# Latent-stage weight loads from a host-tiled layout, and the first up-projection weights and rotary table prefetched before the attention block

A Trainium2 kernel in raw Bass for eight cores, reviewed for correctness before it was run.

## The reference

~~~python
import numpy as np
import jax
import jax.numpy as jnp
def _softmax(x, axis=-1):
    return jax.nn.softmax(x, axis=axis)
def _gelu(x):
    return jax.nn.gelu(x, approximate=True)
def _silu(x):
    return jax.nn.silu(x)
def _sigmoid(x):
    return jax.nn.sigmoid(x)
def _layernorm(x, axis=-1, eps=1e-5):
    m = jnp.mean(x, axis=axis, keepdims=True)
    v = jnp.var(x, axis=axis, keepdims=True)
    return (x - m) / jnp.sqrt(v + eps)
def _scatter_add(tgt, idx, src, axis=0):
    return tgt.at[idx].add(src)
def _segment_sum(src, seg, n):
    return jax.ops.segment_sum(src, seg, n)
kernel_name = 'mk_seq_preln_d1_jaxref_2048_c3ff24'
def setup_inputs(seed: int = 0):
    np.random.seed(seed)
    _w = jnp.asarray
    def _L0_attn_setup():
        import jax, jax.numpy as jnp
        import numpy as np
        EPS = 1e-06
        N_HEADS = 16
        D_NOPE = 128
        D_ROPE = 64
        def rmsnorm(x, g):
            xf = x.astype(jnp.float32)
            n = xf * jax.lax.rsqrt(jnp.mean(xf * xf, axis=-1, keepdims=True) + EPS)
            return n.astype(x.dtype) * g
        def rope(x):
            S, D = (x.shape[-2], x.shape[-1])
            freqs = 1.0 / 10000.0 ** (jnp.arange(0, D, 2, dtype=jnp.float32) / D)
            ang = jnp.arange(S, dtype=jnp.float32)[:, None] * freqs
            ang = jnp.repeat(ang, 2, axis=-1)
            cos, sin = (jnp.cos(ang), jnp.sin(ang))
            x2 = x.reshape(*x.shape[:-1], D // 2, 2)
            xr = jnp.stack([-x2[..., 1], x2[..., 0]], axis=-1).reshape(x.shape)
            return x * cos + xr * sin
        key = jax.random.key(seed)
        ks = jax.random.split(key, 9)
        def w(k, shape):
            return jax.random.normal(k, shape, dtype=jnp.float32) * shape[0] ** (-0.5)
        return {'x': jax.random.normal(ks[0], (2, 2048, 2048), dtype=jnp.float32), 'w_dq': w(ks[1], (2048, 512)), 'g_q': jnp.ones((512,), dtype=jnp.float32), 'w_uq': w(ks[2], (512, 3072)), 'w_dkv': w(ks[3], (2048, 512)), 'g_kv': jnp.ones((512,), dtype=jnp.float32), 'w_ukrope': w(ks[4], (2048, 64)), 'w_uv': w(ks[5], (512, 2048)), 'w_uknope': w(ks[6], (512, 2048)), 'w_o': w(ks[7], (2048, 2048))}
    _L0_attn_in = _L0_attn_setup()
    def _L0_ffn_setup():
        import jax, jax.numpy as jnp
        import numpy as np
        EPS = 1e-08
        def _quantize(w):
            gamma = jnp.mean(jnp.abs(w))
            return jnp.clip(jnp.round(w / (gamma + EPS)), -1.0, 1.0)
        def _bitlinear(x, w):
            return jnp.matmul(x, _quantize(w).T)
        key = jax.random.key(seed)
        k1, k2, k3, k4 = jax.random.split(key, 4)
        d, h = (2048, 5632)
        x = jax.random.normal(k1, (4, 2048, d), dtype=jnp.float32)
        w1 = jax.random.normal(k2, (h, d), dtype=jnp.float32)
        w2 = jax.random.normal(k3, (h, d), dtype=jnp.float32)
        w3 = jax.random.normal(k4, (d, h), dtype=jnp.float32)
        return {'x': x, 'w1': w1, 'w2': w2, 'w3': w3}
    _L0_ffn_in = _L0_ffn_setup()
    _d = {
        "L0_attn_x": _L0_attn_in["x"],
        "L0_attn_w_dq": _L0_attn_in["w_dq"],
        "L0_attn_g_q": _L0_attn_in["g_q"],
        "L0_attn_w_uq": _L0_attn_in["w_uq"],
        "L0_attn_w_dkv": _L0_attn_in["w_dkv"],
        "L0_attn_g_kv": _L0_attn_in["g_kv"],
        "L0_attn_w_ukrope": _L0_attn_in["w_ukrope"],
        "L0_attn_w_uv": _L0_attn_in["w_uv"],
        "L0_attn_w_uknope": _L0_attn_in["w_uknope"],
        "L0_attn_w_o": _L0_attn_in["w_o"],
        "L0_ffn_w1": _L0_ffn_in["w1"],
        "L0_ffn_w2": _L0_ffn_in["w2"],
        "L0_ffn_w3": _L0_ffn_in["w3"],
    }
    _x0 = _d["L0_attn_x"]
    _d["L0_attn_x"] = jax.random.normal(jax.random.fold_in(jax.random.key(seed), 1), (8, 2048, 2048), dtype=_x0.dtype)
    del _x0
    return _d
def reference(L0_attn_x, L0_attn_w_dq, L0_attn_g_q, L0_attn_w_uq, L0_attn_w_dkv, L0_attn_g_kv, L0_attn_w_ukrope, L0_attn_w_uv, L0_attn_w_uknope, L0_attn_w_o, L0_ffn_w1, L0_ffn_w2, L0_ffn_w3):
    def _L0_attn_ref(x, w_dq, g_q, w_uq, w_dkv, g_kv, w_ukrope, w_uv, w_uknope, w_o):
        import jax, jax.numpy as jnp
        import numpy as np
        EPS = 1e-06
        N_HEADS = 16
        D_NOPE = 128
        D_ROPE = 64
        def rmsnorm(x, g):
            xf = x.astype(jnp.float32)
            n = xf * jax.lax.rsqrt(jnp.mean(xf * xf, axis=-1, keepdims=True) + EPS)
            return n.astype(x.dtype) * g
        def rope(x):
            S, D = (x.shape[-2], x.shape[-1])
            freqs = 1.0 / 10000.0 ** (jnp.arange(0, D, 2, dtype=jnp.float32) / D)
            ang = jnp.arange(S, dtype=jnp.float32)[:, None] * freqs
            ang = jnp.repeat(ang, 2, axis=-1)
            cos, sin = (jnp.cos(ang), jnp.sin(ang))
            x2 = x.reshape(*x.shape[:-1], D // 2, 2)
            xr = jnp.stack([-x2[..., 1], x2[..., 0]], axis=-1).reshape(x.shape)
            return x * cos + xr * sin
        B, S, _ = x.shape
        H, Dn, Dr = (N_HEADS, D_NOPE, D_ROPE)
        kv = rmsnorm(x @ w_dkv, g_kv)
        k_nope = (kv @ w_uknope).reshape(B, S, H, Dn).transpose(0, 2, 1, 3)
        v = (kv @ w_uv).reshape(B, S, H, Dn).transpose(0, 2, 1, 3)
        k_rope = rope(x @ w_ukrope)
        q = rmsnorm(x @ w_dq, g_q) @ w_uq
        q = q.reshape(B, S, H, Dn + Dr).transpose(0, 2, 1, 3)
        q_nope, q_rope = (q[..., :Dn], rope(q[..., Dn:]))
        scale = 1.0 / jnp.sqrt(jnp.float32(Dn + Dr))
        scores = jnp.einsum('bhqd,bhkd->bhqk', q_nope, k_nope)
        scores = scores + jnp.einsum('bhqd,bkd->bhqk', q_rope, k_rope)
        scores = scores * scale
        causal = jnp.tril(jnp.ones((S, S), dtype=bool))
        scores = jnp.where(causal, scores, -jnp.inf)
        attn = jax.nn.softmax(scores, axis=-1)
        out = jnp.einsum('bhqk,bhkd->bhqd', attn, v)
        out = out.transpose(0, 2, 1, 3).reshape(B, S, H * Dn)
        return out @ w_o
    def _L0_ffn_ref(x, w1, w2, w3):
        import jax, jax.numpy as jnp
        import numpy as np
        EPS = 1e-08
        def _quantize(w):
            gamma = jnp.mean(jnp.abs(w))
            return jnp.clip(jnp.round(w / (gamma + EPS)), -1.0, 1.0)
        def _bitlinear(x, w):
            return jnp.matmul(x, _quantize(w).T)
        x1 = _bitlinear(x, w1)
        x2 = _bitlinear(x, w2)
        hidden = jax.nn.sigmoid(x1) * x2
        return _bitlinear(hidden, w3)
    x = L0_attn_x
    x = x + _L0_attn_ref(_layernorm(x, axis=-1), L0_attn_w_dq, L0_attn_g_q, L0_attn_w_uq, L0_attn_w_dkv, L0_attn_g_kv, L0_attn_w_ukrope, L0_attn_w_uv, L0_attn_w_uknope, L0_attn_w_o)
    x = x + _L0_ffn_ref(_layernorm(x, axis=-1), L0_ffn_w1, L0_ffn_w2, L0_ffn_w3)
    return x
~~~

## The kernel before

This version passed the check below.

Parts that the change does not touch are left out, as marked.

~~~python
from contextlib import ExitStack
import numpy as np
import ml_dtypes
import concourse.bass as bass
import concourse.mybir as mybir
from concourse.bass_utils import run_bass_kernel_spmd
F32 = mybir.dt.float32
BF16 = mybir.dt.bfloat16
AF = mybir.ActivationFunctionType
OP = mybir.AluOpType
AX = mybir.AxisListType
S, D, H, DN, DR, DQ, DKV, HD = 2048, 2048, 16, 128, 64, 512, 512, 5632
NT, KC, HC = S // 128, D // 128, HD // 128
NEG_MASK = -30000.0
QSCALE = 1.0 / float(np.sqrt(np.float64(192.0)))
N_CORES = 8
GPRE, GW, WROW = 4, 1536, HD * D // 128
GTILES = [(m, c, min(GW, WROW - c)) for m in range(2) for c in range(0, WROW, GW)]
GTILES += [(2, j * GW, GW) for j in range(GPRE + 128 - len(GTILES))]
WTILES = [(2, c, min(2048, WROW - c)) for c in range(GTILES[-1][1] + GW, WROW, 2048)]
GAM_OFFS = [0, 59, 118, len(GTILES) + len(WTILES)]
def w_flat(w):
    return w.ap().rearrange("(p r) d -> p (r d)", p=128)
DEBUG_TAPS = ()
_CACHE = {}
class DSem:
    def __init__(self, nc, name, nway=2):
        self.n = nway
        self.h = [nc.alloc_semaphore(name=name + str(i)) for i in range(nway)]
# ... lines 30 to 34 left out
def _fill_of(p):
    h, i = divmod(p, 8)
    if i in (2, 3):
        return ("rope", h // 4 + 1, 2 * (h % 4) + i - 6) if h % 4 >= 2 and h < 12 else None
    if i < 6:
        return ("qn" if i < 2 else "kn", h + 1, i % 2) if h < H - 1 else None
    return ("v", h // 2 + 1, 2 * (h % 2) + i - 6) if h < H - 2 else None
class Fills:
    def __init__(self):
        self.seq = ([("rope", 0, 0), ("qn", 0, 0), ("qn", 0, 1), ("rope", 0, 1), ("kn", 0, 0), ("kn", 0, 1),
                     ("rope", 0, 2), ("v", 0, 0), ("v", 0, 1), ("rope", 0, 3), ("v", 0, 2), ("v", 0, 3)])
        self.npre = len(self.seq)
        self.at = {}
        for p in range(NP8):
            f = _fill_of(p)
            if f is not None:
                self.at[p] = len(self.seq)
                self.seq.append(f)
        self.act, self.dve, self.pos = [], [], {}
        a = v = 0
        for k, f in enumerate(self.seq):
            a, v = a + (f[0] != "rope"), v + (f[0] == "rope")
            self.act.append(a)
            self.dve.append(v)
            self.pos[f] = k
FL = Fills()
def _batches(p, big):
# ... lines 62 to 65 left out
    for q in range(p):
        n += len(_batches(q, False)) + len(_batches(q, True))
    return n + (len(_batches(p, False)) if big else 0)
def build(debug_taps=()):
    nc = bass.Bass("TRN2", target_bir_lowering=False)
    x_hbm = nc.dram_tensor("x", [S, D], F32, kind="ExternalInput")
    wdq_hbm = nc.dram_tensor("w_dq", [D, DQ], F32, kind="ExternalInput")
    gq_hbm = nc.dram_tensor("g_q", [1, DQ], F32, kind="ExternalInput")
    wuqn_hbm = nc.dram_tensor("w_uqn", [H, 128, 512], F32, kind="ExternalInput")
    wuqr_hbm = nc.dram_tensor("w_uqr", [4, 128, 1024], F32, kind="ExternalInput")
    wdkv_hbm = nc.dram_tensor("w_dkv", [D, DKV], F32, kind="ExternalInput")
    gkv_hbm = nc.dram_tensor("g_kv", [1, DKV], F32, kind="ExternalInput")
    wukr_hbm = nc.dram_tensor("w_ukr_p", [D, DR], F32, kind="ExternalInput")
    wuv_hbm = nc.dram_tensor("w_uv", [H // 2, 128, 1024], F32, kind="ExternalInput")
    wukn_hbm = nc.dram_tensor("w_ukn", [H, 128, 512], F32, kind="ExternalInput")
    wo_hbm = nc.dram_tensor("w_o", [D, D], F32, kind="ExternalInput")
    w_hbm = [nc.dram_tensor(n, [HD, D], F32, kind="ExternalInput")
             for n in ("w1_p", "w2_p", "w3_p")]
    idn_hbm = nc.dram_tensor("idn", [128, 128], BF16, kind="ExternalInput")
    mask_hbm = nc.dram_tensor("maskd", [128, 128], BF16, kind="ExternalInput")
    ktab_hbm = nc.dram_tensor("k_tab", [128, NT * 64], F32, kind="ExternalInput")
    qtab_hbm = nc.dram_tensor("q_tab", [4, 128, 1024], F32, kind="ExternalInput")
    y_hbm = nc.dram_tensor("y", [S, D], F32, kind="ExternalOutput")
    xnew_hbm = nc.dram_tensor("x_new", [S, D], F32, kind="Internal")
    wt_hbm = [nc.dram_tensor(n, [HC, 128, D], BF16, kind="Internal")
              for n in ("w1qT", "w2qT", "w3qT")]
    taps = {}
    def sem(name):
        return nc.alloc_semaphore(name=name)
    def tap_block(name, src_ap):
        pass
    BB = nc.alloc_sbuf_tensor("BB", [128, NT * 2048], BF16)
    BB3 = BB[:, :].rearrange("p (a b) -> p a b", b=2048)
    idn_sb = nc.alloc_sbuf_tensor("idn_sb", [128, 128], BF16)
    mask_sb = nc.alloc_sbuf_tensor("mask_sb", [128, 128], BF16)
    ones_sb = nc.alloc_sbuf_tensor("ones_sb", [128, 128], BF16)
    gpart = nc.alloc_sbuf_tensor("gpart", [128, GAM_OFFS[3]], F32)
    cst = nc.alloc_sbuf_tensor("cst", [128, 4], F32)
    tcol = nc.alloc_sbuf_tensor("tcol", [128, 8], F32)
    s_wo = [sem(f"s_wo{i}") for i in range(4)]
    with ExitStack() as ctx:
        def sb(n, sh, dt):
            return ctx.enter_context(nc.sbuf_tensor(n, sh, dt))
        QB3 = sb("QB", [128, 4, 2048], BF16)
        KV3 = sb("KV", [128, 4, 2048], BF16)
        KR = sb("KR", [128, 2048], BF16)
        _emit_latents(nc, BB3, QB3, KV3, KR, idn_sb, mask_sb, ones_sb, cst, x_hbm, wdq_hbm,
                      wdkv_hbm, wukr_hbm, gq_hbm, gkv_hbm, ktab_hbm, idn_hbm, mask_hbm)
        qn = sb("qn", [128, 2, 2048], BF16)
        kn = sb("kn", [128, 2, 2048], BF16)
        qr = sb("qr", [128, 2, 2048], BF16)
        v = [sb(f"v{i}", [128, 16, 256], BF16) for i in range(2)]
        epr = sb("epr", [128, 2048], BF16)
        opr = sb("opr", [128, 2048], BF16)
        rt1 = sb("rt1", [128, 2, 512], F32)
        rt2 = sb("rt2", [128, 2, 512], F32)
        tab = sb("tab", [128, 2, 512], F32)
        P_b = sb("Pb", [128, 2, 2048], BF16)
        PT_b = sb("PTb", [128, 16, 256], BF16)
        gba = sb("gba", [128, 2, GW], F32)
        wo = [t[:, :, :].rearrange("p a b -> p (a b)").bitcast(BF16) for t in (tab, rt1, rt2)]
        wo += [epr[:, :], opr[:, :]]
        wo += [v[0][:, 8 * i:8 * i + 8, :].rearrange("p a b -> p (a b)") for i in range(2)]
        wo += [QB3[:, i, :] for i in range(4)] + [KV3[:, i, :] for i in range(4)] + [qr[:, 0, :]]
        _emit_attention(nc, BB3, QB3, KV3, KR, idn_sb, mask_sb, ones_sb, gpart, wuqn_hbm, wuqr_hbm, wukn_hbm,
                        wuv_hbm, qtab_hbm, w_hbm, qn, kn, qr, v, epr, opr, rt1, rt2, tab, P_b, PT_b, gba,
                        wo, s_wo, wo_hbm)
        xs = [t[:, :, :].rearrange("p a b -> p (a b)").bitcast(F32) for t in (P_b, PT_b, v[1])]
        xh = [kn[:, i, :] for i in range(2)]
        gw = [gba[:, :, :].rearrange("p a b -> p (a b)")[:, 0:2048],
              qn[:, :, :].rearrange("p a b -> p (a b)").bitcast(F32)]
        _emit_out(nc, BB3, wo, s_wo, xs, xh, gw, gpart, tcol, cst, idn_sb, x_hbm, xnew_hbm, w_hbm)
    dump = nc.alloc_sbuf_tensor("dump", [128, 2048], F32)
    _emit_ffn(nc, BB3, dump, tcol, w_hbm, wt_hbm, xnew_hbm, y_hbm)
    return nc, taps
LA = 6
def _emit_latents(nc, BB3, QB3, KV3, KR, idn_sb, mask_sb, ones_sb, cst, x_hbm, wdq_hbm, wdkv_hbm,
                  wukr_hbm, gq_hbm, gkv_hbm, ktab_hbm, idn_hbm, mask_hbm):
    def sem(name):
        return nc.alloc_semaphore(name="a_" + name)
    s_cq, s_ck = [sem(f"cq{c}") for c in range(4)], [sem(f"ck{c}") for c in range(4)]
    s_cr, s_cg, s_ci, s_cm, s_mem = sem("cr"), sem("cg"), sem("ci"), sem("cm"), sem("mem")
    s_x = DSem(nc, "a_x", 3)
    s_st, s_sd, s_nb, s_xh = sem("st"), sem("sd"), sem("nb"), sem("xh")
    s_tx, s_ea, s_ev = sem("tx"), sem("ea"), sem("ev")
    s_q, s_k, s_r = sem("q"), sem("k"), sem("r")
    s_sq, s_sk = sem("sq"), sem("sk")
    s_lat, s_tl, s_el = sem("lat"), sem("tl"), sem("el")
    with ExitStack() as ctx:
        def sb(n, sh, dt):
            return ctx.enter_context(nc.sbuf_tensor("a_" + n, sh, dt))
        def ps(n, sh, dt=F32):
            return ctx.enter_context(nc.psum_tensor("a_" + n, sh, dt))
        wdq = sb("wdq", [128, KC, 512], BF16)
        wdkv = sb("wdkv", [128, KC, 512], BF16)
        wukr = sb("wukr", [128, KC, 64], BF16)
        g_rep = sb("g_rep", [128, 1024], F32)
        ktab = sb("ktab", [128, NT, 2, 32], F32)
# ... lines 164 to 183 left out
        with nc.Block("latents") as blk:
            @blk.sync
            def _(e):
                e.dma_start(idn_sb[:, :], idn_hbm.ap()).then_inc(s_ci, 16)
                for ti in range(NT):
                    if ti >= 3:
                        e.wait_ge(s_xh, ti - 2)
                    s_x.i(e.dma_start(xs[ti % 3][:, :],
                                      x_hbm.ap()[ti * 128:(ti + 1) * 128, :]), ti)
                    if ti == 2:
                        e.dma_start(g_rep[:, 0:512],
                                    gq_hbm.ap().partition_broadcast(128)).then_inc(s_cg, 16)
                        e.dma_start(g_rep[:, 512:1024],
                                    gkv_hbm.ap().partition_broadcast(128)).then_inc(s_cg, 16)
                        e.dma_start(ktab[:, :, :, :],
                                    ktab_hbm.ap().rearrange("p (t c j) -> p t c j", c=2, j=32)
                                    ).then_inc(s_cg, 16)
                e.dma_start(mask_sb[:, :], mask_hbm.ap()).then_inc(s_cm, 16)
                e.wait_ge(s_cm, 16)
            @blk.gpsimd
            def _(e):
                for c in range(4):
                    e.dma_start(wdq[:, 4 * c:4 * c + 4, :],
                                wdq_hbm.ap()[512 * c:512 * c + 512, :]
                                .rearrange("(k p) j -> p k j", p=128)).then_inc(s_cq[c], 16)
                for c in range(4):
                    e.dma_start(wdkv[:, 4 * c:4 * c + 4, :],
                                wdkv_hbm.ap()[512 * c:512 * c + 512, :]
                                .rearrange("(k p) j -> p k j", p=128)).then_inc(s_ck[c], 16)
                e.dma_start(wukr[:, :, :],
                            wukr_hbm.ap().rearrange("(k p) j -> p k j", p=128)).then_inc(s_cr, 16)
            @blk.vector
            def _(e):
                def stats(ti):
                    s_x.w(e, ti)
                    for c in range(4):
                        e.bn_stats(st6[ti % 2][:, c, :], xs[ti % 3][:, c * 512:(c + 1) * 512])
# ... lines 221 to 233 left out
                def rms(ti, kind):
# ... lines 235 to 237 left out
                    if ti >= 2:
                        e.wait_ge(s_tl, 2 * ti - 2)
                    e.drain()
                    src = ps_k if kind else ps_q[ti % 2]
                    e.scalar_tensor_tensor(lat[ti % 2][:, 512 * kind:512 * kind + 512], src[:, :],
                                           r[:, 4 + kind:5 + kind], g_rep[:, 512 * kind:512 * kind + 512],
                                           op0=OP.mult, op1=OP.mult).then_inc(s_lat, 1)
                def rope(ti):
                    e.wait_ge(s_r, ti + 1)
                    cs = [ktab[:, ti, c, :].unsqueeze(1).broadcast_to([128, 2, 32]) for c in range(2)]
# ... lines 248 to 255 left out
                def evac_lat(ti):
                    tok = slice(ti * 128, (ti + 1) * 128)
                    e.wait_ge(s_tl, 2 * ti + 1)
                    e.tensor_copy(QB3[:, 0:4, tok], ps_la[:, 0:512].rearrange("p (a b) -> p a b", b=128))
                    e.tensor_copy(KR[:, tok], ps_la[:, 512:640]).then_inc(s_el, 1)
                    e.wait_ge(s_tl, 2 * ti + 2)
                    e.tensor_copy(KV3[:, 0:4, tok], ps_lb[:, 0:512].rearrange("p (a b) -> p a b", b=128)
                                  ).then_inc(s_el, 1)
# ... lines 264 to 274 left out
                for ti in range(NT):
# ... lines 276 to 280 left out
                    rms(ti, 1)
                    rope(ti)
                    if ti + LA + 1 < NT:
                        stats(ti + LA + 1)
# ... lines 285 to 328 left out
            def _(e):
# ... lines 330 to 339 left out
                def trans_lat(ti):
# ... lines 341 to 346 left out
                    e.transpose(ps_la[:, 512:640], krt[ti % 2][:, :, :].rearrange("p a b -> p (a b)"),
                                idn_sb[:, :]).then_inc(s_tl, 1)
                    if ti > 0:
                        e.wait_ge(s_el, 2 * ti)
                    for c in range(4):
                        ins = e.transpose(ps_lb[:, c * 128:(c + 1) * 128],
                                          b[:, 512 + c * 128:640 + c * 128], idn_sb[:, :])
                    ins.then_inc(s_tl, 1)
                e.wait_ge(s_ci, 16)
                for ti in range(LA):
                    trans_x(ti)
                for ti in range(NT):
# ... lines 359 to 361 left out
                    if ti >= 2:
                        e.wait_ge(s_lat, 3 * (ti - 2) + 1)
                    for kc in range(KC):
                        if ti == 0 and kc % 4 == 0:
                            e.wait_ge(s_cq[kc // 4], 16)
                        ins = e.matmul(ps_q[ti % 2][:, :], BB3[:, kc, tok], wdq[:, kc, :],
                                       start=(kc == 0), stop=(kc == KC - 1))
                    ins.then_inc(s_q, 1)
                    if ti >= 1:
                        e.wait_ge(s_lat, 3 * (ti - 1) + 2)
                    for kc in range(KC):
                        if ti == 0 and kc % 4 == 0:
                            e.wait_ge(s_ck[kc // 4], 16)
                        ins = e.matmul(ps_k[:, :], BB3[:, kc, tok], wdkv[:, kc, :],
                                       start=(kc == 0), stop=(kc == KC - 1))
                    ins.then_inc(s_k, 1)
                    if ti == 0:
                        e.wait_ge(s_cr, 16)
                    else:
                        e.wait_ge(s_lat, 3 * (ti - 1) + 3)
                    for kc in range(KC):
                        ins = e.matmul(ps_rb[:, 0:64], BB3[:, kc, tok],
                                       wukr[:, kc, :], start=(kc == 0), stop=(kc == KC - 1))
                    ins.then_inc(s_r, 1)
                    if ti > 0:
                        trans_lat(ti - 1)
                    if ti + LA < NT:
                        trans_x(ti + LA)
                trans_lat(NT - 1)
def _emit_attention(nc, BB3, QB3, KV3, KR, idn_sb, mask_sb, ones_sb, gpart, wuqn_hbm, wuqr_hbm, wukn_hbm, wuv_hbm,
                    qtab_hbm, w_hbm, qn, kn, qr, v, epr, opr, rt1, rt2, tab, P_b, PT_b, gba, wo, s_wo, wo_hbm):
    def sem(name):
        return nc.alloc_semaphore(name="c_" + name)
    s_wqn, s_wkn, s_wqr, s_wv = sem("wqn"), sem("wkn"), sem("wqr"), sem("wv")
    s_tab, s_qa = sem("tab"), [sem("qa0"), sem("qa1")]
    s_f, s_fa, s_fv, s_rp = sem("f"), sem("fa"), sem("fv"), sem("rp")
    s_ss, s_sb, s_ms, s_mb, s_es, s_eb = sem("ss"), sem("sb"), sem("ms"), sem("mb"), sem("es"), sem("eb")
    s_t, s_tc = sem("t"), sem("tc")
    s_rl, s_dg, s_rb, s_rc, s_pv, s_o = sem("rl"), sem("dg"), sem("rb"), sem("rc"), sem("pv"), sem("o")
    s_hi, s_lo = sem("hi"), sem("lo")
    s_ga, s_gua = [sem(f"ga{i}") for i in range(2)], sem("gua")
    with ExitStack() as ctx:
        def sb(n, sh, dt):
            return ctx.enter_context(nc.sbuf_tensor("c_" + n, sh, dt))
        def ps(n, sh, dt=F32):
            return ctx.enter_context(nc.psum_tensor("c_" + n, sh, dt))
        wuqn = sb("wuqn", [128, 4, 128], BF16)
        wukn = sb("wukn", [128, 4, 128], BF16)
        wuqr = sb("wuqr", [128, 4, 256], BF16)
        wuv = sb("wuv", [128, 4, 256], BF16)
        P_s = [sb(f"Ps{i}", [128, 1024], BF16) for i in range(2)]
        PT_s = sb("PTs", [128, 8, 256], BF16)
        dg = sb("dg", [128, 2, 4, 128], BF16)
        rhi = sb("rhi", [128, 2], BF16)
        rlb = sb("rlb", [128, 256], F32)
        mcol = sb("mcol", [128, 4, 4], F32)
# ... lines 418 to 424 left out
        def wait_evacuated(e, f, half=1):
            if FL.seq[f][0] == "rope":
                e.wait_ge(s_fv, FL.dve[f])
            else:
                e.wait_ge(s_fa, 2 * FL.act[f] - 1 + half)
        with nc.Block("attention") as blk:
            @blk.sync
            def _(e):
                def table(n):
                    if n > 0:
                        e.wait_ge(s_fv, n)
                    e.dma_start(tab[:, :, :], qtab_hbm.ap()[n % 4, :, :]
                                .rearrange("p (c j) -> p c j", j=512)).then_inc(s_tab, 16)
                def assemble(h):
                    e.wait_ge(s_rp, 4 * (h // 4) + 4)
                    if h >= 2:
                        e.wait_ge(s_sb, 16 * (h - 1))
                    r = h % 4 * 32
                    for c in range(4):
                        e.dma_start(qr[32 * c:32 * c + 32, h % 2, :],
                                    (opr if c % 2 else epr)[r:r + 32, :]).then_inc(s_qa[h % 2], 16)
                def gload(k):
                    m, c0, w = GTILES[k]
                    if k >= 2:
                        e.wait_ge(s_gua, k - 1)
                    e.dma_start(gba[:, k % 2, 0:w], w_flat(w_hbm[m])[:, c0:c0 + w]).then_inc(s_ga[k % 2], 16)
                for n in range(5):
                    table(n)
                    if n < GPRE:
                        gload(n)
                assemble(0)
                assemble(1)
                for p in range(NP8):
                    h, i = divmod(p, 8)
                    gload(GPRE + p)
                    if i == (5 if h % 4 == 3 else 0) and 1 <= h < H - 1:
                        assemble(h + 1)
                    if p - 2 in FL.at and FL.seq[FL.at[p - 2]][0] == "rope" and FL.dve[FL.at[p - 2]] < 16:
                        table(FL.dve[FL.at[p - 2]])
            @blk.gpsimd
            def _(e):
                def wload(kind, n):
                    dst, src, s, last = {"qn": (wuqn, wuqn_hbm, s_wqn, 1), "kn": (wukn, wukn_hbm, s_wkn, 1),
                                         "rope": (wuqr, wuqr_hbm, s_wqr, 3), "v": (wuv, wuv_hbm, s_wv, 3)}[kind]
                    if n > 0:
                        e.wait_ge(s_f, 2 * FL.pos[(kind, n - 1, last)] + 2)
                    e.dma_start(dst[:, :, :], src.ap()[n, :, :].rearrange("p (k j) -> p k j", k=4)
                                ).then_inc(s, 16)
                def diag(p):
                    c = lcol[:, p % 4, :]
                    e.wait_ge(s_rl, p + 1)
                    e.tensor_copy(rhi[:, :], c[:, 4:6]).then_inc(s_hi, 1)
# ... lines 477 to 485 left out
                    e.tensor_tensor(dg[:, 1, at, :], idn2, c[:, 2:4].unsqueeze(2).broadcast_to([128, 2, 128]),
                                    op=OP.mult).then_inc(s_dg, 1)
                def rope(k):
                    g, c = FL.seq[k][1:]
                    n = FL.dve[k]
                    e.wait_ge(s_fv, n)
                    if g > 0:
                        e.wait_ge(s_qa[0], 64 * 2 * g)
                        e.wait_ge(s_qa[1], 64 * 2 * g)
                    cs = slice(512 * c, 512 * c + 512)
                    e.tensor_tensor(epr[:, cs], rt1[:, 0, :], rt2[:, 1, :], op=OP.subtract)
                    e.tensor_tensor(opr[:, cs], rt1[:, 1, :], rt2[:, 0, :], op=OP.add).then_inc(s_rp, 1)
                wload("rope", 0)
                wload("qn", 0)
                wload("kn", 0)
                wload("v", 0)
                for n in range(4):
                    rope(FL.pos[("rope", 0, n)])
                wload("qn", 1)
                wload("kn", 1)
                wload("rope", 1)
                wload("v", 1)
                def wo_load(k0, k1):
                    for kc in range(k0, k1):
                        e.dma_start(wo[kc], wo_hbm.ap()[kc * 128:(kc + 1) * 128, :]).then_inc(s_wo[kc // 4], 16)
                for p in range(NP8):
                    h, i = divmod(p, 8)
                    if p >= 1:
                        diag(p - 1)
                    if p in FL.at:
                        kind, n, c = FL.seq[FL.at[p]]
                        if kind == "rope":
                            rope(FL.at[p])
                        if kind in ("qn", "kn") and c == 1 and n + 1 < H:
                            wload(kind, n + 1)
                        if kind == "rope" and c == 3 and n + 1 < 4:
                            wload(kind, n + 1)
                        if kind == "v" and c == 3 and n + 1 < 8:
                            wload(kind, n + 1)
                    if p == 96:
                        e.wait_ge(s_fv, 16)
                        e.wait_ge(s_rp, 16)
                        wo_load(0, 3)
                    if p == 116:
                        e.wait_ge(s_qa[0], 64 * 8)
                        e.wait_ge(s_qa[1], 64 * 8)
                        e.wait_ge(s_pv, 112)
                        e.wait_ge(s_f, 2 * FL.pos[("qn", 15, 1)] + 2)
                        wo_load(3, 11)
                    if p == 119:
                        e.wait_ge(s_f, 2 * FL.pos[("kn", 15, 1)] + 2)
                        wo_load(11, 15)
                    if p == 122:
# ... lines 539 to 543 left out
            def _(e):
                def proj(f, out):
                    kind, n, c = FL.seq[f]
                    if kind in ("qn", "kn"):
                        w, s, src = (wuqn, s_wqn, QB3) if kind == "qn" else (wukn, s_wkn, KV3)
                        e.wait_ge(s, 16 * n + 16)
                        for j in range(2):
                            for kc in range(4):
                                ins = e.matmul(out[:, j * 512:j * 512 + 512], w[:, kc, :],
                                               src[:, kc, c * 1024 + j * 512:c * 1024 + j * 512 + 512],
                                               start=(kc == 0), stop=(kc == 3))
                            ins.then_inc(s_f, 1)
                    elif kind == "rope":
                        e.wait_ge(s_wqr, 16 * n + 16)
                        for j in range(2):
                            for kc in range(4):
                                ins = e.matmul(out[:, j * 512:j * 512 + 512],
                                               wuqr[:, kc, j * 128:j * 128 + 128],
                                               QB3[:, kc, c * 512:c * 512 + 512],
                                               start=(kc == 0), stop=(kc == 3))
                            ins.then_inc(s_f, 1)
                    else:
                        e.wait_ge(s_wv, 16 * n + 16)
                        for j in range(4):
                            kt = 4 * c + j
                            for kc in range(4):
                                ins = e.matmul(out[:, j * 256:j * 256 + 256],
                                               KV3[:, kc, kt * 128:kt * 128 + 128], wuv[:, kc, :],
                                               start=(kc == 0), stop=(kc == 3))
                            if j % 2:
                                ins.then_inc(s_f, 1)
                def scores(p, qi, out, chunks):
                    b = p // 8 % 2
                    q = slice(qi * 128, qi * 128 + 128)
                    klen = qi * 128 + 128
                    last = klen - 1
                    for c in chunks:
                        w = min(512, klen - c * 512)
                        e.matmul(out[:, c * 512:c * 512 + w], qn[:, b, q], kn[:, b, c * 512:c * 512 + w],
                                 start=True, stop=False)
                    for c in chunks:
# ... lines 585 to 592 left out
                def small(p):
# ... lines 594 to 600 left out
                    if i == 0:
                        e.wait_ge(s_fa, 2 * FL.act[FL.pos[("kn", h, 1)]])
                        e.wait_ge(s_qa[h % 2], 64 * (h // 2) + 64)
                    scores(p, i, ps0, range(i // 4 + 1)).then_inc(s_ss, 1)
                def big(p):
# ... lines 606 to 616 left out
                def trans(p, which, batches):
                    P = P_b[:, p % 2, :] if which else P_s[p % 2][:, :]
# ... lines 619 to 639 left out
                def values(n):
                    Q, which = divmod(n, 2)
                    h, m = divmod(Q, 4)
                    J = 7 - m if which else m
                    PT = PT_b if which else PT_s
# ... lines 645 to 647 left out
                    if Q % 8 == 0:
                        e.wait_ge(s_fa, 2 * FL.act[FL.pos[("v", h // 2, 3)]])
                    for kt in range(2 * J + 2):
                        c0 = 128 if kt == 2 * J + 1 else 0
# ... lines 652 to 683 left out
            def _(e):
                def rope(f, src):
                    n = FL.dve[f] - 1
                    e.wait_ge(s_f, 2 * f + 2)
                    e.wait_ge(s_tab, 16 * n + 16)
                    if n >= 1:
                        e.wait_ge(s_rp, n)
                    src = src.rearrange("p (c j) -> p c j", j=512)
                    cs = [tab[:, c, :].unsqueeze(1).broadcast_to([128, 2, 512]) for c in range(2)]
                    e.tensor_tensor(rt1[:, :, :], src, cs[0], op=OP.mult)
                    e.tensor_tensor(rt2[:, :, :], src, cs[1], op=OP.mult).then_inc(s_fv, 1)
                def max_small(p):
                    e.wait_ge(s_ss, p + 1)
# ... lines 697 to 707 left out
                def copies(p, which, batches):
                    half = (15 - p % 8 if which else p % 8) % 2 * 128
                    PT = PT_b if which else PT_s
# ... lines 711 to 719 left out
                def scale_out(n):
                    Q, which = divmod(n, 2)
                    h, m = divmod(Q, 4)
                    J = 7 - m if which else m
# ... lines 724 to 753 left out
            def _(e):
                def evacuate(f, src, half):
                    kind, n, c = FL.seq[f]
                    e.wait_ge(s_f, 2 * f + 1 + half)
                    src = src[:, 512 * half:512 * half + 512]
                    if kind == "v":
# ... lines 760 to 805 left out
def _emit_out(nc, BB3, wo, s_wo, xs, xh, gw, gpart, tcol, cst, idn_sb, x_hbm, xnew_hbm, w_hbm):
    def sem(name):
        return nc.alloc_semaphore(name="o_" + name)
# ... lines 809 to 812 left out
    NW = len(WTILES)
    with ExitStack() as ctx:
        def sb(n, sh, dt=F32):
            return ctx.enter_context(nc.sbuf_tensor("o_" + n, sh, dt))
# ... lines 817 to 822 left out
        acc = [ctx.enter_context(nc.psum_tensor(f"o_acc{i}", [128, 512], F32)) for i in range(4)]
        pt = [ctx.enter_context(nc.psum_tensor(f"o_pt{i}", [128, 1024], BF16)) for i in range(2)]
        ps_g = ctx.enter_context(nc.psum_tensor("o_g", [128, 512], F32))
        with nc.Block("out") as blk:
            @blk.sync
            def _(e):
# ... lines 829 to 833 left out
                def gload(j):
                    if j >= 2:
                        e.wait_ge(s_gu, j - 1)
                    m, c, w = WTILES[j]
                    e.dma_start(gw[j % 2][:, 0:w], w_flat(w_hbm[m])[:, c:c + w]).then_inc(s_g[j % 2], 16)
                for ti in range(3):
                    xload(ti)
# ... lines 841 to 852 left out
            def _(e):
# ... lines 854 to 863 left out
                for ti in range(NT):
                    tok = slice(ti * 128, (ti + 1) * 128)
                    for n4 in range(4):
                        if ti > 0:
                            e.wait_ge(s_ad, 4 * (ti - 1) + n4 + 1)
                        for kc in range(KC):
                            if ti == 0 and n4 == 0 and kc % 4 == 0:
                                e.wait_ge(s_wo[kc // 4], 64)
                            ins = e.matmul(acc[n4][:, :], BB3[:, kc, tok], wo[kc][:, n4 * 512:(n4 + 1) * 512],
                                           start=(kc == 0), stop=(kc == KC - 1))
# ... lines 874 to 940 left out
FT, NP = 1024, 2
NSTG, NWQ = 3, 4
NI = 132
def _emit_ffn(nc, BB3, dump, tcol, w_hbm, wt_hbm, xnew_hbm, y_hbm):
    def sem(name):
        return nc.alloc_semaphore(name="f_" + name)
# ... lines 947 to 955 left out
    with ExitStack() as ctx:
        h_sb = ctx.enter_context(nc.sbuf_tensor("h_sb", [128, HC * FT], BF16))
        stg = [ctx.enter_context(nc.sbuf_tensor(f"stg{i}", [128, 2048], F32))
               for i in range(NSTG)]
        wq = [ctx.enter_context(nc.sbuf_tensor(f"wq{i}", [128, 2048], BF16))
              for i in range(NWQ)]
        Bs = ctx.enter_context(nc.sbuf_tensor("Bs", [128, 2048], BF16))
        pf = [ctx.enter_context(nc.psum_tensor(f"pf{i}", [128, 1024], F32))
# ... lines 964 to 971 left out
        with nc.Block("ffn") as blk:
# ... lines 973 to 1085 left out
            def _(e):
# ... lines 1087 to 1091 left out
                for p in range(NP):
                    for i in range(88):
                        c, m = divmod(i, 2)
                        C = p * HC + c
# ... lines 1096 to 1102 left out
                        w = wq[i % NWQ]
                        for kc in range(KC):
                            for hf in range(2):
                                t0 = p * FT + hf * 512
                                ins = e.matmul(
                                    px(m, c)[:, hf * 512:(hf + 1) * 512],
                                    w[:, kc * 128:(kc + 1) * 128],
                                    BB3[:, kc, t0:t0 + 512],
                                    start=(kc == 0), stop=(kc == KC - 1))
                        ins.then_inc(s_pe, 1)
                    for i in range(88, NI):
                        r, q = divmod(i - 88, 11)
                        R = 4 * p + r
# ... lines 1116 to 1135 left out
def _prep_consts():
# ... lines 1137 to 1140 left out
    out = {}
    out["k_tab"] = np.ascontiguousarray(
        cs.reshape(2, NT, 128, 32).transpose(2, 1, 0, 3)
    ).reshape(128, NT * 64).astype(np.float32)
    q = cs.transpose(0, 2, 1) / np.sqrt(np.float64(192.0))
    q = np.tile(q, (1, 4, 1)).reshape(2, 128, 4, 512)
    out["q_tab"] = np.ascontiguousarray(
        q.transpose(2, 1, 0, 3)).reshape(4, 128, 1024).astype(np.float32)
    ii, jj = np.meshgrid(np.arange(128), np.arange(128), indexing="ij")
    out["maskd"] = np.where(jj <= ii, 0.0, NEG_MASK).astype(ml_dtypes.bfloat16)
    out["idn"] = np.eye(128, dtype=ml_dtypes.bfloat16)
    return out
def _per_head(w, n, width):
    w = np.asarray(w, np.float32).reshape(4, 128, n, width)
    return np.ascontiguousarray(w.transpose(2, 1, 0, 3)).reshape(n, 128, 4 * width)
def _uq_rope(w):
    w = np.asarray(w, np.float32).reshape(DQ, 4, 4, 192)[:, :, :, 128:]
    w = w.reshape(DQ, 4, 4, 32, 2).transpose(0, 1, 4, 2, 3)
    return _per_head(np.ascontiguousarray(w).reshape(DQ, 1024), 4, 256)
def _up_blocks(w):
    w = np.asarray(w, np.float32).reshape(HC, 128, KC, 128)
    return np.ascontiguousarray(w.transpose(0, 3, 2, 1)).reshape(HD, D)
def _down_blocks(w):
    w = np.asarray(w, np.float32).reshape(4, 512, 11, 4, 128)
    return np.ascontiguousarray(w.transpose(0, 2, 4, 3, 1)).reshape(HD, D)
def kernel(L0_attn_x, L0_attn_w_dq, L0_attn_g_q, L0_attn_w_uq, L0_attn_w_dkv,
           L0_attn_g_kv, L0_attn_w_ukrope, L0_attn_w_uv, L0_attn_w_uknope,
           L0_attn_w_o, L0_ffn_w1, L0_ffn_w2, L0_ffn_w3):
    if "nc" not in _CACHE:
        _CACHE["nc"], _CACHE["taps"] = build(DEBUG_TAPS)
    nc = _CACHE["nc"]
    consts = _prep_consts()
    kperm = np.concatenate([np.arange(0, 64, 2), np.arange(1, 64, 2)])
    uq = np.asarray(L0_attn_w_uq, np.float32).reshape(DQ, H, 192)
    common = {
        "w_dq": np.ascontiguousarray(np.asarray(L0_attn_w_dq, np.float32)),
        "g_q": np.ascontiguousarray(np.asarray(L0_attn_g_q, np.float32)
                                    .reshape(1, DQ)),
        "w_uqn": _per_head(np.ascontiguousarray(uq[:, :, :DN])
                           .reshape(DQ, H * DN), H, DN),
        "w_uqr": _uq_rope(L0_attn_w_uq),
        "w_dkv": np.ascontiguousarray(np.asarray(L0_attn_w_dkv, np.float32)),
        "g_kv": np.ascontiguousarray(np.asarray(L0_attn_g_kv, np.float32)
                                     .reshape(1, DKV)),
        "w_ukr_p": np.ascontiguousarray(
            np.asarray(L0_attn_w_ukrope, np.float32)[:, kperm]),
        "w_uv": _per_head(L0_attn_w_uv, H // 2, 2 * DN),
        "w_ukn": _per_head(L0_attn_w_uknope, H, DN),
        "w_o": np.ascontiguousarray(np.asarray(L0_attn_w_o, np.float32)),
        "w1_p": _up_blocks(L0_ffn_w1),
        "w2_p": _up_blocks(L0_ffn_w2),
        "w3_p": _down_blocks(L0_ffn_w3),
        "idn": consts["idn"], "maskd": consts["maskd"],
        "k_tab": consts["k_tab"], "q_tab": consts["q_tab"],
    }
    x = np.asarray(L0_attn_x, np.float32)
    in_maps = []
    for b in range(N_CORES):
        m = dict(common)
        m["x"] = np.ascontiguousarray(x[b])
        in_maps.append(m)
    res = run_bass_kernel_spmd(nc, in_maps, core_ids=list(range(N_CORES)))
    return np.stack([np.asarray(r["y"], np.float32) for r in res.results])
~~~

## The change

The three latent weights are re-tiled on the host by `_row_tiles`, so each partition's data is one contiguous run and every load is a plain `[128, n]` slice. The head-0 up-projection weights and the first query rotary table are now loaded during the latents block, so the first projections of the attention block do not have to wait for them. To allow this, their buffers and semaphores move out to `build`, and the attention block keeps only the reloads from index 1 on.

~~~diff
--- before.py
+++ after.py
@@ -68,15 +68,15 @@
     return n + (len(_batches(p, False)) if big else 0)
 def build(debug_taps=()):
     nc = bass.Bass("TRN2", target_bir_lowering=False)
     x_hbm = nc.dram_tensor("x", [S, D], F32, kind="ExternalInput")
-    wdq_hbm = nc.dram_tensor("w_dq", [D, DQ], F32, kind="ExternalInput")
+    wdq_hbm = nc.dram_tensor("w_dq", [128, KC * DQ], F32, kind="ExternalInput")
     gq_hbm = nc.dram_tensor("g_q", [1, DQ], F32, kind="ExternalInput")
     wuqn_hbm = nc.dram_tensor("w_uqn", [H, 128, 512], F32, kind="ExternalInput")
     wuqr_hbm = nc.dram_tensor("w_uqr", [4, 128, 1024], F32, kind="ExternalInput")
-    wdkv_hbm = nc.dram_tensor("w_dkv", [D, DKV], F32, kind="ExternalInput")
+    wdkv_hbm = nc.dram_tensor("w_dkv", [128, KC * DKV], F32, kind="ExternalInput")
     gkv_hbm = nc.dram_tensor("g_kv", [1, DKV], F32, kind="ExternalInput")
-    wukr_hbm = nc.dram_tensor("w_ukr_p", [D, DR], F32, kind="ExternalInput")
+    wukr_hbm = nc.dram_tensor("w_ukr_p", [128, KC * DR], F32, kind="ExternalInput")
     wuv_hbm = nc.dram_tensor("w_uv", [H // 2, 128, 1024], F32, kind="ExternalInput")
     wukn_hbm = nc.dram_tensor("w_ukn", [H, 128, 512], F32, kind="ExternalInput")
     wo_hbm = nc.dram_tensor("w_o", [D, D], F32, kind="ExternalInput")
     w_hbm = [nc.dram_tensor(n, [HD, D], F32, kind="ExternalInput")
@@ -108,19 +108,23 @@
             return ctx.enter_context(nc.sbuf_tensor(n, sh, dt))
         QB3 = sb("QB", [128, 4, 2048], BF16)
         KV3 = sb("KV", [128, 4, 2048], BF16)
         KR = sb("KR", [128, 2048], BF16)
+        wup = [sb(n, [128, 4, w], BF16) for n, w in (("wuqr", 256), ("wuqn", 128), ("wukn", 128), ("wuv", 256))]
+        s_up = [sem("s_" + n) for n in ("wqr", "wqn", "wkn", "wv")]
+        tab = sb("tab", [128, 2, 512], F32)
+        s_tab = sem("s_tab")
+        first = list(zip(wup, (wuqr_hbm, wuqn_hbm, wukn_hbm, wuv_hbm), s_up))
         _emit_latents(nc, BB3, QB3, KV3, KR, idn_sb, mask_sb, ones_sb, cst, x_hbm, wdq_hbm,
-                      wdkv_hbm, wukr_hbm, gq_hbm, gkv_hbm, ktab_hbm, idn_hbm, mask_hbm)
+                      wdkv_hbm, wukr_hbm, gq_hbm, gkv_hbm, ktab_hbm, idn_hbm, mask_hbm, first, tab, s_tab, qtab_hbm)
         qn = sb("qn", [128, 2, 2048], BF16)
         kn = sb("kn", [128, 2, 2048], BF16)
         qr = sb("qr", [128, 2, 2048], BF16)
         v = [sb(f"v{i}", [128, 16, 256], BF16) for i in range(2)]
         epr = sb("epr", [128, 2048], BF16)
         opr = sb("opr", [128, 2048], BF16)
         rt1 = sb("rt1", [128, 2, 512], F32)
         rt2 = sb("rt2", [128, 2, 512], F32)
-        tab = sb("tab", [128, 2, 512], F32)
         P_b = sb("Pb", [128, 2, 2048], BF16)
         PT_b = sb("PTb", [128, 16, 256], BF16)
         gba = sb("gba", [128, 2, GW], F32)
         wo = [t[:, :, :].rearrange("p a b -> p (a b)").bitcast(BF16) for t in (tab, rt1, rt2)]
@@ -128,9 +132,9 @@
         wo += [v[0][:, 8 * i:8 * i + 8, :].rearrange("p a b -> p (a b)") for i in range(2)]
         wo += [QB3[:, i, :] for i in range(4)] + [KV3[:, i, :] for i in range(4)] + [qr[:, 0, :]]
         _emit_attention(nc, BB3, QB3, KV3, KR, idn_sb, mask_sb, ones_sb, gpart, wuqn_hbm, wuqr_hbm, wukn_hbm,
                         wuv_hbm, qtab_hbm, w_hbm, qn, kn, qr, v, epr, opr, rt1, rt2, tab, P_b, PT_b, gba,
-                        wo, s_wo, wo_hbm)
+                        wo, s_wo, wo_hbm, wup, s_up, s_tab)
         xs = [t[:, :, :].rearrange("p a b -> p (a b)").bitcast(F32) for t in (P_b, PT_b, v[1])]
         xh = [kn[:, i, :] for i in range(2)]
         gw = [gba[:, :, :].rearrange("p a b -> p (a b)")[:, 0:2048],
               qn[:, :, :].rearrange("p a b -> p (a b)").bitcast(F32)]
@@ -139,9 +143,9 @@
     _emit_ffn(nc, BB3, dump, tcol, w_hbm, wt_hbm, xnew_hbm, y_hbm)
     return nc, taps
 LA = 6
 def _emit_latents(nc, BB3, QB3, KV3, KR, idn_sb, mask_sb, ones_sb, cst, x_hbm, wdq_hbm, wdkv_hbm,
-                  wukr_hbm, gq_hbm, gkv_hbm, ktab_hbm, idn_hbm, mask_hbm):
+                  wukr_hbm, gq_hbm, gkv_hbm, ktab_hbm, idn_hbm, mask_hbm, first, tab, s_tab, qtab_hbm):
     def sem(name):
         return nc.alloc_semaphore(name="a_" + name)
     s_cq, s_ck = [sem(f"cq{c}") for c in range(4)], [sem(f"ck{c}") for c in range(4)]
     s_cr, s_cg, s_ci, s_cm, s_mem = sem("cr"), sem("cg"), sem("ci"), sem("cm"), sem("mem")
@@ -197,22 +201,28 @@
                                     gkv_hbm.ap().partition_broadcast(128)).then_inc(s_cg, 16)
                         e.dma_start(ktab[:, :, :, :],
                                     ktab_hbm.ap().rearrange("p (t c j) -> p t c j", c=2, j=32)
                                     ).then_inc(s_cg, 16)
+                e.dma_start(tab[:, :, :], qtab_hbm.ap()[0, :, :]
+                            .rearrange("p (c j) -> p c j", j=512)).then_inc(s_tab, 16)
                 e.dma_start(mask_sb[:, :], mask_hbm.ap()).then_inc(s_cm, 16)
                 e.wait_ge(s_cm, 16)
             @blk.gpsimd
             def _(e):
+                def wload(dst, src, width, c, n, s):
+                    k = KC // n
+                    e.dma_start(dst[:, k * c:k * c + k, :],
+                                src.ap()[:, k * width * c:k * width * (c + 1)]
+                                .rearrange("p (k j) -> p k j", j=width)).then_inc(s, 16)
                 for c in range(4):
-                    e.dma_start(wdq[:, 4 * c:4 * c + 4, :],
-                                wdq_hbm.ap()[512 * c:512 * c + 512, :]
-                                .rearrange("(k p) j -> p k j", p=128)).then_inc(s_cq[c], 16)
+                    wload(wdq, wdq_hbm, 512, c, 4, s_cq[c])
                 for c in range(4):
-                    e.dma_start(wdkv[:, 4 * c:4 * c + 4, :],
-                                wdkv_hbm.ap()[512 * c:512 * c + 512, :]
-                                .rearrange("(k p) j -> p k j", p=128)).then_inc(s_ck[c], 16)
-                e.dma_start(wukr[:, :, :],
-                            wukr_hbm.ap().rearrange("(k p) j -> p k j", p=128)).then_inc(s_cr, 16)
+                    wload(wdkv, wdkv_hbm, 512, c, 4, s_ck[c])
+                wload(wukr, wukr_hbm, 64, 0, 1, s_cr)
+                e.wait_ge(s_tl, 2)
+                for dst, src, s in first:
+                    e.dma_start(dst[:, :, :], src.ap()[0, :, :].rearrange("p (k j) -> p k j", k=4)
+                                ).then_inc(s, 16)
             @blk.vector
             def _(e):
                 def stats(ti):
                     s_x.w(e, ti)
@@ -388,13 +398,14 @@
                     if ti + LA < NT:
                         trans_x(ti + LA)
                 trans_lat(NT - 1)
 def _emit_attention(nc, BB3, QB3, KV3, KR, idn_sb, mask_sb, ones_sb, gpart, wuqn_hbm, wuqr_hbm, wukn_hbm, wuv_hbm,
-                    qtab_hbm, w_hbm, qn, kn, qr, v, epr, opr, rt1, rt2, tab, P_b, PT_b, gba, wo, s_wo, wo_hbm):
+                    qtab_hbm, w_hbm, qn, kn, qr, v, epr, opr, rt1, rt2, tab, P_b, PT_b, gba, wo, s_wo, wo_hbm,
+                    wup, s_up, s_tab):
     def sem(name):
         return nc.alloc_semaphore(name="c_" + name)
-    s_wqn, s_wkn, s_wqr, s_wv = sem("wqn"), sem("wkn"), sem("wqr"), sem("wv")
-    s_tab, s_qa = sem("tab"), [sem("qa0"), sem("qa1")]
+    s_wqr, s_wqn, s_wkn, s_wv = s_up
+    s_qa = [sem("qa0"), sem("qa1")]
     s_f, s_fa, s_fv, s_rp = sem("f"), sem("fa"), sem("fv"), sem("rp")
     s_ss, s_sb, s_ms, s_mb, s_es, s_eb = sem("ss"), sem("sb"), sem("ms"), sem("mb"), sem("es"), sem("eb")
     s_t, s_tc = sem("t"), sem("tc")
     s_rl, s_dg, s_rb, s_rc, s_pv, s_o = sem("rl"), sem("dg"), sem("rb"), sem("rc"), sem("pv"), sem("o")
@@ -404,12 +415,9 @@
         def sb(n, sh, dt):
             return ctx.enter_context(nc.sbuf_tensor("c_" + n, sh, dt))
         def ps(n, sh, dt=F32):
             return ctx.enter_context(nc.psum_tensor("c_" + n, sh, dt))
-        wuqn = sb("wuqn", [128, 4, 128], BF16)
-        wukn = sb("wukn", [128, 4, 128], BF16)
-        wuqr = sb("wuqr", [128, 4, 256], BF16)
-        wuv = sb("wuv", [128, 4, 256], BF16)
+        wuqr, wuqn, wukn, wuv = wup
         P_s = [sb(f"Ps{i}", [128, 1024], BF16) for i in range(2)]
         PT_s = sb("PTs", [128, 8, 256], BF16)
         dg = sb("dg", [128, 2, 4, 128], BF16)
         rhi = sb("rhi", [128, 2], BF16)
@@ -430,10 +438,9 @@
         with nc.Block("attention") as blk:
             @blk.sync
             def _(e):
                 def table(n):
-                    if n > 0:
-                        e.wait_ge(s_fv, n)
+                    e.wait_ge(s_fv, n)
                     e.dma_start(tab[:, :, :], qtab_hbm.ap()[n % 4, :, :]
                                 .rearrange("p (c j) -> p c j", j=512)).then_inc(s_tab, 16)
                 def assemble(h):
                     e.wait_ge(s_rp, 4 * (h // 4) + 4)
@@ -448,9 +455,10 @@
                     if k >= 2:
                         e.wait_ge(s_gua, k - 1)
                     e.dma_start(gba[:, k % 2, 0:w], w_flat(w_hbm[m])[:, c0:c0 + w]).then_inc(s_ga[k % 2], 16)
                 for n in range(5):
-                    table(n)
+                    if n > 0:
+                        table(n)
                     if n < GPRE:
                         gload(n)
                 assemble(0)
                 assemble(1)
@@ -465,10 +473,9 @@
             def _(e):
                 def wload(kind, n):
                     dst, src, s, last = {"qn": (wuqn, wuqn_hbm, s_wqn, 1), "kn": (wukn, wukn_hbm, s_wkn, 1),
                                          "rope": (wuqr, wuqr_hbm, s_wqr, 3), "v": (wuv, wuv_hbm, s_wv, 3)}[kind]
-                    if n > 0:
-                        e.wait_ge(s_f, 2 * FL.pos[(kind, n - 1, last)] + 2)
+                    e.wait_ge(s_f, 2 * FL.pos[(kind, n - 1, last)] + 2)
                     e.dma_start(dst[:, :, :], src.ap()[n, :, :].rearrange("p (k j) -> p k j", k=4)
                                 ).then_inc(s, 16)
                 def diag(p):
                     c = lcol[:, p % 4, :]
@@ -494,12 +501,8 @@
                         e.wait_ge(s_qa[1], 64 * 2 * g)
                     cs = slice(512 * c, 512 * c + 512)
                     e.tensor_tensor(epr[:, cs], rt1[:, 0, :], rt2[:, 1, :], op=OP.subtract)
                     e.tensor_tensor(opr[:, cs], rt1[:, 1, :], rt2[:, 0, :], op=OP.add).then_inc(s_rp, 1)
-                wload("rope", 0)
-                wload("qn", 0)
-                wload("kn", 0)
-                wload("v", 0)
                 for n in range(4):
                     rope(FL.pos[("rope", 0, n)])
                 wload("qn", 1)
                 wload("kn", 1)
@@ -1152,8 +1155,11 @@
     return out
 def _per_head(w, n, width):
     w = np.asarray(w, np.float32).reshape(4, 128, n, width)
     return np.ascontiguousarray(w.transpose(2, 1, 0, 3)).reshape(n, 128, 4 * width)
+def _row_tiles(w):
+    w = np.asarray(w, np.float32)
+    return np.ascontiguousarray(w.reshape(KC, 128, -1).transpose(1, 0, 2)).reshape(128, -1)
 def _uq_rope(w):
     w = np.asarray(w, np.float32).reshape(DQ, 4, 4, 192)[:, :, :, 128:]
     w = w.reshape(DQ, 4, 4, 32, 2).transpose(0, 1, 4, 2, 3)
     return _per_head(np.ascontiguousarray(w).reshape(DQ, 1024), 4, 256)
@@ -1172,19 +1178,18 @@
     consts = _prep_consts()
     kperm = np.concatenate([np.arange(0, 64, 2), np.arange(1, 64, 2)])
     uq = np.asarray(L0_attn_w_uq, np.float32).reshape(DQ, H, 192)
     common = {
-        "w_dq": np.ascontiguousarray(np.asarray(L0_attn_w_dq, np.float32)),
+        "w_dq": _row_tiles(L0_attn_w_dq),
         "g_q": np.ascontiguousarray(np.asarray(L0_attn_g_q, np.float32)
                                     .reshape(1, DQ)),
         "w_uqn": _per_head(np.ascontiguousarray(uq[:, :, :DN])
                            .reshape(DQ, H * DN), H, DN),
         "w_uqr": _uq_rope(L0_attn_w_uq),
-        "w_dkv": np.ascontiguousarray(np.asarray(L0_attn_w_dkv, np.float32)),
+        "w_dkv": _row_tiles(L0_attn_w_dkv),
         "g_kv": np.ascontiguousarray(np.asarray(L0_attn_g_kv, np.float32)
                                      .reshape(1, DKV)),
-        "w_ukr_p": np.ascontiguousarray(
-            np.asarray(L0_attn_w_ukrope, np.float32)[:, kperm]),
+        "w_ukr_p": _row_tiles(np.asarray(L0_attn_w_ukrope, np.float32)[:, kperm]),
         "w_uv": _per_head(L0_attn_w_uv, H // 2, 2 * DN),
         "w_ukn": _per_head(L0_attn_w_uknope, H, DN),
         "w_o": np.ascontiguousarray(np.asarray(L0_attn_w_o, np.float32)),
         "w1_p": _up_blocks(L0_ffn_w1),
~~~

## The check

The check is the build for the chip, then a run in the instruction-level simulator with its race detector on. The run must end, and the outputs must be finite and agree with the reference within bounds. The ways it can end:

A. it passes
B. a data race: two accesses to the same memory (SBUF, PSUM or DRAM) that nothing orders, a PSUM bank conflict among them
C. a semaphore race: a wait that different increments can meet, or an increment or clear that is not ordered with a wait and can change what the wait sees
D. deadlock or hang: instructions wait on each other for ever, whether the build finds the cycle, the simulator stops, or the run times out
E. NaN or inf turns up in an output or on the way
F. wrong values: finite, but they differ from the reference by more than the check allows
G. a read of memory that was never written or still holds another tile's data, or an access out of bounds
H. the build refuses the kernel: no space, an operand or instruction that the hardware rules do not allow, or a check of the builder such as low-precision accumulation
I. the chip stops the program with an error

## The review, before the run

**Host layout.** `_row_tiles` reshapes to (16, 128, w), transposes to (128, 16, w) and flattens. Column `k*w + j` of row p is therefore original row `k*128 + p`.
- `wload` slices `k*width*c : k*width*(c+1)`. With n=4 this is 2048 columns into `dst[:, 4c:4c+4, :]`, the same mapping as the old `"(k p) j -> p k j"`.
- For `wukr`, n=1, k=16 and width 64 give 1024 columns, which matches `[128, KC * DR]`.
- `kperm` is still applied before tiling.
- The fp32-to-bf16 cast stays on the gpsimd queue. An 8 KiB source row has a precedent in `wo_load`.

**Pairing.** `wup`, the HBM tuple and `s_up` all use the order rope, qn, kn, v. The unpackings `wuqr, wuqn, wukn, wuv = wup` and `s_wqr, s_wqn, s_wkn, s_wv = s_up` agree with it.

**First-weight loads.** The writer is the gpsimd DMA in latents and the reader is PE `proj`.
- They are ordered by `e.wait_ge(s, 16 * n + 16)`, or the `s_wqr`/`s_wv` equivalent.
- The semaphore is allocated in `build` and never reused. `s_wo` already crosses from attention to out in this way.
- Reload n waits for `s_f >= 2*pos[(kind, n-1, last)] + 2`, which follows PE's wait on load n-1. Increments 16 and 32 never overlap.
- All remaining `wload` calls have n ≥ 1, so dropping `if n > 0` cannot index n = -1.

**Rotary table.** Load 0 is issued by sync in latents. DVE `rope` waits for `s_tab >= 16`, then increments `s_fv`.
- `table(1)` waits for `s_fv >= 1`, so load 1 cannot overwrite live data or mix increments with load 0.
- The startup loop runs tables 1 to 4. The later calls use `FL.dve` 5 to 15. That is 16 loads in total, as before.
- The alias `wo[0]` on `tab` is still guarded by `s_fv >= 16` and `s_rp >= 16`.

**New wait.** `e.wait_ge(s_tl, 2)` on gpsimd needs `trans_lat(0)`, which PE runs in trip ti=1.
- That trip needs the `wdq`, `wdkv` and `wukr` loads, all issued before the wait, plus the x and constant loads from sync.
- No `wait_ge` in latents is on the semaphores of the `first` loads, so there is no cycle. PE is the only incrementer of `s_tl`.

**Aliasing.** `wup` and `tab` are allocated before the inner stack of `_emit_latents`, so no `a_` buffer overlaps a DMA still in flight at block end. The `wup` bytes are reused only after the outer context closes, when every load has been consumed by PE.

**Names.** The SBUF names `wuqr`, `wuqn`, `wukn`, `wuv` and semaphores `s_wqr`, `s_wqn`, `s_wkn`, `s_wv`, `s_tab` do not clash with anything shown.

**Space, the least certain point.** The Trainium skill's SBUF page gives about 208 KiB usable per partition, or 212,992 bytes.
- Globals are about 67,000 B, and QB, KV and KR are 36,864 B. `wup` is 6,144 B and `tab` 4,096 B, giving about 114,100 B.
- Latents adds 16,384×2 + 2,048 + 4,096×2 + 3×8,192 (about 67,600 B), reaching about 181,700 B. About 31 KB remains for `xh`, `lat`, `krt` and statistics, which should fit.
- Attention's total is unchanged at about 211.5 KB, because buffers only moved.
- The out stage now also holds `wup`, at about 200,100 B. This leaves about 12.8 KB for its own `o_` tensors, down from about 19 KB. Their sizes are not shown. The large tiles `xs`, `xh` and `gw` are borrowed from attention, so the `o_` tensors are probably small statistics.

**PSUM and numerics.** No bank, matmul group or arithmetic is changed.

The least trust belongs to the SBUF budget in latents and in `_emit_out`.

Chances: A 0.89, B 0.02, C 0.02, D 0.01, E 0.005, F 0.01, G 0.01, H 0.03, I 0.005.

Forecast: A

## The result

The version passed the check. It also gave the right result on a Trainium2 chip.

## Why

The version passed the check and was right on the chip. No run of an altered version is shown, so each slip below is "not run" and rests on the code.

**Host layout.** `_row_tiles` uses `w.reshape(KC, 128, -1).transpose(1, 0, 2)`. Column `k*width + j` of row p is therefore original row `k*128 + p`, as under the old `"(k p) j -> p k j"`. For `wdq`, chunk c covers source columns 2048c to 2048c+2047 and fills `dst[:, 4c:4c+4, :]`. The matmuls still pair `BB3[:, kc, tok]` with `wdq[:, kc, :]`. Reshaping to `(128, KC, -1)` instead would keep every shape legal and pair the wrong rows, giving finite wrong values (not run).

**Pairing of the moved buffers.** The buffers, the HBM tensors and `s_up` all stand in the order rope, qn, kn, v, and `wuqr, wuqn, wukn, wuv = wup` unpacks them in that order. `wuqn` and `wukn` have one shape, and so do `wuqr` and `wuv`. A swap of either such pair in the HBM tuple alone would therefore build and load the wrong weights for index 0 (not run).

**First weights.** No `wait_ge` shown in the latents block is on the semaphores of these four DMAs. The data is ordered by PE's `e.wait_ge(s, 16 * n + 16)` and its `s_wqr` and `s_wv` forms, on the same handles that the prefetch increments. Had the attention block kept its own fresh semaphores, PE's first fill, a rope, would wait for 16 that never comes. `s_f` would stay at 0, DVE's `rope` would wait on `s_f`, and gpsimd would wait on `s_fv` in `rope`, before its reloads. That is a hang (not run).

**Reloads.** Load 1 of qn waits for `s_f >= 2*2 + 2 = 6`, since `("qn", 0, 1)` is entry 2 of `seq`. For kn, rope and v the values are 12, 20 and 24. PE raises `s_f` to each of these values only after the matmuls of that kind that read load 0, and before those it has waited for 16. So no increment of load 1 can stand in for one of load 0.

**Rotary table.** Sync issues load 0 in latents, and the attention loop skips it with `if n > 0`. `table(1)` waits for `s_fv >= 1`, which DVE gives after its wait for `s_tab >= 16` and its two reads of `tab`. Without that guard, `table(0)` would run again with `wait_ge(s_fv, 0)`. Its write to `tab` would be unordered with DVE's read, and every later table wait could be met one load early (not run).

**The gpsimd wait.** `e.wait_ge(s_tl, 2)` stands after all nine latent weight loads. PE gives both increments in `trans_lat(0)`, called in trip 1, after its trip 0 waits on `s_cq`, `s_ck` and `s_cr`. Placed before the `wukr` load, this wait would hang. PE would stop at `e.wait_ge(s_cr, 16)` in trip 0, before `trans_lat(0)`, while gpsimd waited for `s_tl` with the `wukr` load still behind it (not run).

**Lifetime and space.** `wup` and `tab` come from the outer stack, before the inner stack of `_emit_latents`. Closing that block cannot hand their bytes to another tensor while a load is in flight. Attention's total, 211,468 bytes over the tensors shown, only changes order. Latents now carries 10,240 bytes more, and the out stage 6,144 more. The passing build shows that both fit.

The evidence does not settle how much SBUF is left in those two stages, or how much time the prefetch saves.

## On a chip

A simulator run shows one timing of the DMAs, while on the chip a DMA's bytes land through up to 16 engines that finish independently, and the DMA page of the Trainium skill says that only the full count of 16 means all have landed. Here each load that crosses the block boundary is awaited at the full count on a semaphore whose next load cannot start earlier, as the code shows. The chip run gave the right result.

## The review in hindsight

The review was right. Its deciding step was to follow each prefetched load across the block boundary: "The semaphore is allocated in `build` and never reused." With the reload wait, "`s_f >= 2*pos[(kind, n-1, last)] + 2`", and `table(1)` behind `s_fv >= 1`, this closed the race and the semaphore question by lines of code.

It also derived the new layout index by index, and placed the `s_tl` wait after the loads that PE needs first.

It named space in latents and in the out stage as the least certain point and gave H 0.03. That was fair, as some tensor sizes there are left out. The build settled it.

## What to carry to other kernels

When a load moves into an earlier block, check that its buffer and its semaphore both outlive that block, that the consumer waits on the same handle, and that the old load is gone, so that the counts still match. Check that the first reload waits for something the consumer signals only after it has used the prefetched data. For a new wait on a queue, list the loads still behind it and ask whether the engine that must signal needs any of them. When a host re-tiling replaces a strided access pattern, write out which original row lands at each partition and column.
